# A change to a kernel

A Trainium2 kernel in raw Bass. Each change is traced through the code before it is run; then its result is given, and at the end why.

## The inputs

From the reference program:

~~~python
kernel_name = 'mk_flamingo_gated_d1_seqx_r8_82ab09'
~~~

The reference program's inputs, by name, type and shape:

~~~text
x: float32 [8, 128, 256]
ctx_2048: float32 [8, 128, 256]
g_xattn: float32 [1]
g_ffn: float32 [1]
L0_xattn_Wq: float32 [128, 128]
L0_xattn_bq: float32 [128]
L0_xattn_Wk: float32 [128, 128]
L0_xattn_bk: float32 [128]
L0_xattn_Wv: float32 [128, 128]
L0_xattn_bv: float32 [128]
L0_xattn_Wo: float32 [128, 128]
L0_xattn_bo: float32 [128]
L0_ffn_w_router: float32 [256, 32]
L0_ffn_corr_bias: float32 [32]
L0_ffn_gate_w: float32 [32, 256, 176]
L0_ffn_up_w: float32 [32, 256, 176]
L0_ffn_down_w: float32 [32, 176, 256]
L0_ffn_sh_gate_w: float32 [256, 352]
L0_ffn_sh_up_w: float32 [256, 352]
L0_ffn_sh_down_w: float32 [352, 256]
~~~

## The kernel

This version passes the check below. Parts that the changes do not touch are left out, as marked.

~~~python
from contextlib import ExitStack
import concourse.bass as bass
from concourse import mybir
F32 = mybir.dt.float32
F16 = mybir.dt.float16
I32 = mybir.dt.int32
U32 = mybir.dt.uint32
ALU = mybir.AluOpType
ACT = mybir.ActivationFunctionType
AXX = mybir.AxisListType.X
B, C, T = 8, 128, 256
NH, KC = 16, 8
# ... lines 13 to 15 left out
KT = T // 128
GROUPS, TOPG, TOPK = 8, 4, 6
SCALE = float(KC) ** -0.5
EPS = 1e-5
WS = 64.0
# ... lines 21 to 32 stand in the diff
SPARE = NE * CAP
NB = (N * TOPK + NE * 127) // 128
PAY = T + 2 * NE
DUMP = TOPK * N
SPARES = NB - N * TOPK // 128
# ... lines 38 to 41 left out
WD = 2 * 2 * T
WX = WW + WD
TABLE_STEPS = 12
# ... lines 45 to 51 stand in the diff
ACT_PADS = 8
# ... lines 53 to 63 stand in the diff
def use(job, n):
    return USES[slot(job)] * n + TURNS.index(job) // RING
def build(nc, x, ctx_in, g_xattn, g_ffn, Wq, bq, Wk, bk, Wv, bv, Wo, bo, w_router, corr_bias,
          gate_w, up_w, down_w, sh_gate_w, sh_up_w, sh_down_w, out):
    with ExitStack() as stack:
        def sb(name, shape, dt=F32):
            return stack.enter_context(nc.sbuf_tensor(name, shape, dt))
        def sem(name):
            return stack.enter_context(nc.semaphore(name))
# ... lines 73 to 80 left out
        bias = sb("bias", [128, 4])
        gates = sb("gates", [128, 2])
        tg = sb("tg", [128, 2])
        tg_ws = sb("tg_ws", [128, 1])
# ... lines 85 to 98 stand in the diff
        qk32 = sb("qk32", [128, 2, T])
        v32 = sb("v32", [128, KT, 128])
        qkh = sb("qkh", [128, 2, T], F16)
# ... lines 102 to 111 left out
        ring_w = wide[:, 0:WR * WX // 2].bitcast(F16)
        rD = sb("rD", [128, T])
        ob = sb("ob", [128, T])
# ... lines 115 to 122 stand in the diff
        pay16 = [pay[:, i, 0:T].bitcast(F16) for i in range(2)]
        xT32 = sb("xT32", [128, KT, 128])
        xT_room = sb("xT", [128, B * KT * 128])
        xT = xT_room[:, :].bitcast(F16).rearrange("p (b k a t) -> p b k a t", b=B, k=KT, a=2)
# ... lines 127 to 138 left out
        counting = sb("counting", [128, 2 * (NE + 1) + (B + 1) + 8 * NE + B + NE + SPARES + 10 * WB], I32)
# ... lines 140 to 189 left out
        ps = stack.enter_context(nc.psum_tensor("ps", [128, 8, 512], F32))
        def ring(job):
            s = slot(job)
            return ps[:, 2 * s:2 * s + 2, :].rearrange("p a b -> p (a b)")
        def od(par):
            return ps[:, 6 + par, :]
        filled = [sem(f"ring_filled{s}") for s in range(RING)]
        emptied = [sem(f"ring_emptied{s}") for s in range(RING)]
# ... lines 198 to 208 left out
        qkv0_ready = sem("qkv0_ready")
        qs0_filled = sem("qs0_filled")
        ks0_filled = sem("ks0_filled")
        stacks0_ready = sem("stacks0_ready")
        keys_kept = sem("keys_kept")
        tanh_done = sem("tanh_done")
# ... lines 215 to 226 stand in the diff
        rt_step = sem("rt_step")
        bias_filled = sem("bias_filled")
        w_in = [sem(f"w_in{i}") for i in range(RAW)]
# ... lines 230 to 276 left out
        def wait_filled(eng, job, n):
            eng.wait_ge(filled[slot(job)], use(job, n) + 1)
        def wait_emptied(eng, job, n):
            eng.wait_ge(emptied[slot(job)], use(job, n) + 1)
        def link(eng, semaphore, base, count):
            done = [0]
            def step(instruction):
                done[0] += 1
                assert done[0] <= count
                instruction.then_inc(semaphore, 1)
                eng.wait_ge(semaphore, base + done[0])
            return step
# ... lines 289 to 324 left out
        def has(kind, job):
            if job[0] == "A" or job == "NMT":
                return kind < B
            if job[0] == "B":
                return 1 <= kind <= B
            if job in ("PROJ", "QS", "KS"):
                return kind < B - 1
            return kind >= (3 if job == "RK" else 2)
        @block.sync
        def _(sp):
            for i, w in enumerate((Wq, Wk, Wv, Wo)):
                sp.dma_start(wnat[:, i, :], w).then_inc(consts_in, 16)
            for i, v in enumerate((bq, bk, bv, bo)):
                sp.dma_start(bias[:, i:i + 1], v.rearrange("(p a) -> p a", a=1)).then_inc(consts_in, 16)
# ... lines 339 to 384 left out
            for e in range(0, SP_PADS, 4):
                for i, row in enumerate(entries(mybir.EngineType.SP, pad_place, e, 4, SPARE)):
                    sp.dma_start(XS[bass.ds(row, 128)], filling[:, :]).then_inc(pads_sent, 16)
            sp.wait_ge(table_ready, 1)
            rows_sent(sp)
            for b in range(WB - 1):
                row = entry(mybir.EngineType.SP, row_of, b, SPARE + 128 * (SPARES - 1))
                sp.dma_start(bx[:, b, :], XS[bass.ds(row, 128)]).then_inc(bx_in[b], 16)
# ... lines 393 to 403 left out
            for b in range(B):
                sp.wait_ge(out_ready, b + 1)
                sp.dma_start(out[b], xs[:, b, :]).then_inc(out_done, 16)
# ... lines 407 to 410 left out
        def _(pool):
# ... lines 412 to 433 left out
            def split_low(p):
                pool.wait_ge(split_hi, p + 1)
                nc.gpsimd.tensor_tensor(qkl[:, :, :], qk32[:, :, :], qkh[:, :, :], ALU.subtract).then_inc(split_lo, 1)
# ... lines 437 to 445 left out
                nc.gpsimd.tensor_tensor(ctxv[:, 0:128], ctxb[:, b, 0:128], zeros[:, :], ALU.add).then_inc(ctx_placed, 1)
                nc.gpsimd.tensor_tensor(ctxv[:, 128:T], ctxb[:, b, 128:T], zeros[:, :], ALU.add).then_inc(ctx_placed, 1)
# ... lines 448 to 465 stand in the diff
                nc.gpsimd.tensor_tensor(high, x, no, ALU.add).then_inc(pay_step, 1)
                nc.gpsimd.tensor_tensor(slot_base[:, par:par + 1], first_slot[:, bass.ds(c, 1)], zeros[:, 0:1], ALU.add)\
                    .then_inc(pay_step, 1)
                pool.wait_ge(pay_step, 3 * c + 2)
                nc.gpsimd.tensor_tensor(low, x, high, ALU.subtract).then_inc(pay_step, 1)
            def send(c, par, ks=range(TOPK)):
# ... lines 472 to 476 left out
                for k in ks:
                    nc.gpsimd.indirect_dma_start(XS, bass.IndirectOffsetOnAxis(ap=place[:, par, k:k + 1], axis=0),
                                                 pay[:, par, :], None).then_inc(sent[par], 16)
            def low_tokens(n):
                wait_emptied(pool, "XT", n)
                nc.gpsimd.tensor_tensor(xT[:, n - 2, :, 1, :], xT32[:, :, :], xT[:, n - 2, :, 0, :], ALU.subtract)\
                    .then_inc(xT_lo, 1)
            def period(kind, n):
                par = kind % 2
                for job in POOL_TURNS:
                    if job == "context" and has(kind, "PROJ"):
                        wait_filled(pool, "PROJ", n)
                        place_ctx(n + 2)
                    elif job == "split" and has(kind, "PROJ"):
                        split_low(n + 1)
                    elif job == "xT" and has(kind, "XT"):
                        low_tokens(n)
                    elif job == "values" and 1 <= kind < B:
                        wait_emptied(pool, "PROJ", n - 1)
# ... lines 496 to 507 stand in the diff
            send(B - 1, (B - 1) % 2)
            def place_block(b, j, u, given):
# ... lines 510 to 515 left out
                nc.gpsimd.indirect_dma_start(PICKED, bass.IndirectOffsetOnAxis(ap=bid[:, j:j + 1], axis=0),
# ... lines 517 to 519 left out
        def _(act):
            act.dma_start(xs[:, :, :], x.rearrange("b p t -> p b t")).then_inc(x_in, 16)
            act.wait_ge(consts_in, 16 * 12)
            act.activation(tg[:, :], gates[:, :], ACT.Tanh).then_inc(tanh_done, 1)
            act.wait_ge(tanh_done, 1)
            act.activation(tg_ws[:, :], tg[:, 1:2], ACT.Copy, scale=1.0 / WS).then_inc(tanh_done, 1)
# ... lines 526 to 538 stand in the diff
                act.activation(kS[:, par, :, :], src.rearrange("p (j t) -> p j t", j=NJ), ACT.Identity,
                               bias=onesrow[:, 0:1]).then_inc(semaphore, 1)
            def keep_keys(par):
                act.activation(kB[:, :, :], kS[:, par, :, :], ACT.Copy).then_inc(keys_kept, 1)
            def exps(u, b, n, kind):
                wait_filled(act, f"B{u}", n)
                if not (kind == 1 and u < NP):
                    act.wait_ge(p_used, 4 * b + u // 2 - 1)
# ... lines 547 to 553 stand in the diff
            act.wait_ge(ks0_filled, 1)
            stack_k(ring("A0"), 0, stacks0_ready)
            act.wait_ge(stacks0_ready, 2)
            def scale_weights(r, i, kind):
                act.wait_ge(w_in[i], (r - i) * (48 // RAW) + 48)
                if kind > 0 or i > 1:
                    act.wait_ge(stored, (r - 1) * 32)
                act.activation(W[:, i % 2, :, 0, :], wraw[:, i, :, :, :].rearrange("p k a m -> p k (a m)"), ACT.Copy,
                               scale=WS).then_inc(w_hi, 1)
                act.activation(D[:, i % 2, :, 0, :], draw[:, i, :, :], ACT.Copy, scale=WS).then_inc(d_hi, 1)
            def keep_tokens(n, kind):
                c = n - 2
                token = ring("XT")[:, 0:256].rearrange("p (k t) -> p k t", k=KT)
                if kind > 2:
                    act.wait_ge(xT_lo, c)
                    wait_filled(act, "LG", n - 1)
                act.activation(xT32[:, :, :], token, ACT.Copy).then_inc(xT_ready, 1)
                act.activation(xT[:, c, :, 0, :], token, ACT.Copy).then_inc(emptied[slot("XT")], 1)
            def exp_logits(n, kind):
# ... lines 573 to 593 stand in the diff
                    elif job == "QS":
                        wait_filled(act, job, n)
                        if kind >= 1:
                            wait_emptied(act, "NMT", n - 1)
                        stack_q(ring(job), 1 - par, emptied[slot(job)])
                    elif job == "KS":
                        wait_filled(act, job, n)
                        if kind >= 1:
                            act.wait_ge(keys_kept, n)
                            wait_filled(act, "A7", n - 1)
                        stack_k(ring(job), 1 - par, emptied[slot(job)])
# ... lines 605 to 615 stand in the diff
                if not fresh:
                    act.wait_ge(y_done, i - 1)
                act.activation(hT[:, buf, 0, :, :], ps[0:MH, HT_BANK[buf], 0:256].rearrange("p (c t) -> p c t", c=2),
                               ACT.Copy).then_inc(hT_hi, 1)
            for i in range(2 * B):
                buf = i % 2
                if i == 2:
                    wait_filled(act, "XT", B + 1)
                    keep_tokens(B + 1, B + 1)
                if i == 3:
                    wait_filled(act, "LG", B + 1)
                    exp_logits(B + 1, B + 1)
                act.wait_ge(gu_done, i + 1)
# ... lines 629 to 634 stand in the diff
                    act.wait_ge(tb_step, 1)
                if PADS_AT <= i < PADS_AT + ACT_PADS:
                    e = SP_PADS + i - PADS_AT
                    row, = entries(mybir.EngineType.Activation, pad_place, e, 1, SPARE)
                    act.dma_start(XS[bass.ds(row, 128)], filling[:, :]).then_inc(more_pads_sent, 16)
            high(2 * B - 1, 1)
            def fetch(b, j, row):
                if since(b, WB):
                    act.wait_ge(bid_done, b - WB + 1)
                act.dma_start(bx[:, j, :], XS[bass.ds(row, 128)]).then_inc(bx_in[j], 16)
            def keep_xT(b, buf):
                if not until(b):
                    return
                loads = act.value_load(loads_of[0:1, bass.ds(b, 1)], min_val=16, max_val=16 * NE)
# ... lines 649 to 653 left out
                act.activation(bxT[:, buf, :, :, :],
                               ps[:, 6 + buf, :].bitcast(F16)[:, 0:512].rearrange("p (a k t) -> p a k t", a=2, k=KT),
                               ACT.Copy).then_inc(bxT_done, 1)
            def row(b):
                return entry(mybir.EngineType.Activation, row_of, b, SPARE + 128 * (SPARES - 1))
            def step(b, j, u, given):
                buf = j % 2
                keep_xT(b + 1, 1 - buf)
                if until(b + WB - 1):
                    given["row"] = row(b + WB - 1)
                if until(b):
                    act.wait_ge(bgu_done, b + 1)
                    if isinstance(b, int) and b >= 2:
                        act.wait_ge(bh_done, b - 1)
                    act.activation(bsg[:, buf, :], ps[:, buf, 0:M], ACT.Silu, scale=1.0 / WS).then_inc(bsilu_done, 1)
                if until(b + WB - 1):
                    fetch(b + WB - 1, (j + WB - 1) % WB, given["row"])
                if since(b, 1) and until(b - 1):
                    act.wait_ge(bhT_filled, b)
                    if since(b, 3):
                        act.wait_ge(by_filled, b - 1)
                    act.activation(bhT[:, 1 - buf, 0, :, :], ps[0:MH, 3 - buf, 0:256].rearrange("p (c t) -> p c t", c=2),
                                   ACT.Copy).then_inc(bhT_hi, 1)
# ... lines 677 to 681 left out
        def _(pe):
            def take(job, n, first=False):
                before = use(job, n)
                if not (isinstance(before, int) and before == 0):
                    pe.wait_ge(emptied[slot(job)], before)
# ... lines 687 to 691 left out
            def project(dst, par, b, semaphore):
# ... lines 693 to 697 left out
                last.then_inc(semaphore, 1)
            def stack_rows(dst, side, semaphore):
# ... lines 700 to 705 left out
                last.then_inc(semaphore, 1)
            pe.wait_ge(wt_ready, 1)
            pe.wait_ge(xn_ready, 1)
# ... lines 709 to 711 left out
            pe.matmul(od(1)[:, 0:1], wT[:, 3, :], bias[:, 2:3], start=True, stop=True).then_inc(bias_filled, 1)
# ... lines 713 to 716 left out
            pe.wait_ge(stacks0_ready, 2)
            def scores_max(u, n, kind, par):
                J, pair = divmod(u, 2)
                if u == 0 and kind > 0:
                    wait_emptied(pe, "KS", n - 1)
                    wait_emptied(pe, "QS", n - 1)
                out = ring(f"A{u}").rearrange("p (i s t) -> p i s t", i=2, s=KT)
                for tc in range(KT):
                    for i in range(2):
                        row = 32 * (2 * pair + i)
                        last = pe.matmul(out[:, i, tc, :], qS[row:row + 32, par, J, 128 * tc:128 * tc + 128],
                                         kS[row:row + 32, par, J, :], start=True, stop=True, tile_position=(row, 0))
                last.then_inc(filled[slot(f"A{u}")], 1)
            def scores_exp(u, n, par):
                J, pair = divmod(u, 2)
                if u == 0:
                    wait_emptied(pe, "NMT", n - 1)
                    pe.wait_ge(keys_kept, n)
                out = ring(f"B{u}").rearrange("p (i s t) -> p i s t", i=2, s=KT)
                for sc in range(KT):
                    for i in range(2):
                        row = 32 * (2 * pair + i)
                        last = pe.matmul(out[:, i, sc, :], kB[row:row + 32, J, 128 * sc:128 * sc + 128],
                                         q2S[row:row + 32, par, J, :], start=True, stop=True, tile_position=(row, 0))
                last.then_inc(filled[slot(f"B{u}")], 1)
            def weigh(J, n, kind, par):
# ... lines 743 to 749 left out
                for sc in range(KT):
                    first, end = J == 0 and sc == 0, J == NJ - 1 and sc == KT - 1
                    for g in range(NG):
                        rows = slice(32 * g, 32 * g + 32)
                        pe.matmul(od(par)[rows, 0:T], vM[:, par, sc, J, rows], Pb[:, (2 * J + g // 2) % NP, g % 2, sc, :],
                                  start=first, stop=end, skip_group_check=True, tile_position=(0, 32 * g))
                    for g in range(NG):
                        rows = slice(32 * g, 32 * g + 32)
                        last = pe.matmul(od(par)[rows, T:2 * T], onesM[:, J, rows],
# ... lines 759 to 761 left out
            def project_o(n):
                pe.wait_ge(o_step, O_STEPS * (n - 1))
# ... lines 764 to 770 stand in the diff
            def logits(n):
                pe.wait_ge(xT_ready, n - 1)
                for k in range(KT):
                    last = pe.matmul(ring("LG")[:, 0:NE], xT32[:, k, :], wr[:, k, :], start=(k == 0), stop=(k == KT - 1))
                last.then_inc(filled[slot("LG")], 1)
            def rank(c, dst, semaphore):
# ... lines 777 to 779 left out
                pe.matmul(dst[:, 0:NE], ones16[:, :], emsum[:, :], start=False, stop=True).then_inc(semaphore, 1)
            def period(kind, n):
                par = kind % 2
                for job in TURNS:
                    take(job, n)
                    s = slot(job)
                    if not has(kind, job):
                        pe.sem_inc(filled[s], 1)
                        pe.sem_inc(emptied[s], 1)
                        continue
                    if job[0] == "A":
                        scores_max(int(job[1]), n, kind, par)
                    elif job[0] == "B":
# ... lines 793 to 798 left out
                    elif job == "PROJ":
                        pe.wait_ge(xn_ready, n + 2)
# ... lines 801 to 811 left out
                    elif job == "NMT":
                        wait_emptied(pe, "A7", n)
# ... lines 814 to 863 left out
            for job in TURNS[:TURNS.index("LG") + 1]:
# ... lines 865 to 874 left out
                else:
                    pe.sem_inc(filled[slot(job)], 1)
                    pe.sem_inc(emptied[slot(job)], 1)
            wait_emptied(pe, "XT", B + 1)
            rank(B - 2, ps[:, RANK_BANK[0], :], rank_filled)
            shared(3)
            wait_emptied(pe, "LG", B + 1)
# ... lines 882 to 906 left out
            def step(b, j, u, given):
                buf = j % 2
                if u == 0:
                    given[0] = place_in_ring(b)
                turn_x(b + 1, (j + 1) % WB)
                if until(b):
                    pe.wait_ge(bxT_done, b + 1)
                    n = 0
                    for k in range(KT):
                        for a, w in ((0, 0), (0, 1), (1, 0)):
                            last = pe.matmul(ps[:, buf, 0:2 * M], bxT[:, buf, a, k, :],
                                             ring_w[:, bass.ds(given[u] + (2 * k + w) * 2 * M, 2 * M)],
                                             start=(n == 0), stop=(n == 5))
                            n += 1
                    last.then_inc(bgu_done, 1)
                if u + 1 < given["count"] and until(b + 1):
                    given[u + 1] = place_in_ring(b + 1)
                if u < 2 and since(b, 2):
                    given[u - 2] = place_in_ring(b - 2)
                if since(b, 1) and until(b - 1):
                    pe.wait_ge(bh_done, b)
                    for c in range(2):
                        last = pe.transpose(ps[0:MH, 3 - buf, 128 * c:128 * c + 128],
                                            bh[:, 1 - buf, MH * c:MH * c + MH], ident[:, :])
                    last.then_inc(bhT_filled, 1)
                if since(b, 2) and until(b - 2):
                    pe.wait_ge(bhT_done, b - 1)
                    n = 0
                    for c in range(2):
                        for a, w in ((0, 0), (0, 1), (1, 0)):
                            last = pe.matmul(ps[:, 4 + buf, 0:T], bhT[:, buf, a, c, :],
                                             ring_w[0:MH, bass.ds(given[u - 2] + (WW + (2 * c + w) * T), T)],
                                             start=(n == 0), stop=(n == 5))
                            n += 1
                    last.then_inc(by_filled, 1)
# ... lines 942 to 954 left out
        def _(dve):
            dve.memset(zeros[:, :], 0.0).then_inc(memsets, 1)
            for tile in (nmx[:, :, :, :, :], pick[:, :, :, :, :, :], onesM[:, :, :]):
# ... lines 958 to 963 stand in the diff
            dve.memset(delta[:, :, :], 0.0).then_inc(memsets, 1)
            dve.memset(place_of[:, 0:2], 0).then_inc(memsets, 1)
# ... lines 966 to 992 left out
            for b in range(B):
                dve.bn_stats(st[:, b, :], xs[:, b, :]).then_inc(ln1, 1)
            dve.wait_ge(ln1, B)
# ... lines 996 to 1030 stand in the diff
                if u == 0 and kind > 0:
                    wait_filled(dve, "NMT", n - 1)
                dve.tensor_reduce(nmx[:, :, J, 2 * pair:2 * pair + 2, ROW].rearrange("p c g -> p g c"),
                                  ring(f"A{u}").rearrange("p (i c s) -> p i c s", i=2, c=KT), AXX,
                                  ALU.max, negate=True).then_inc(emptied[slot(f"A{u}")], 1)
            def stack_maxima(n, par, kind):
                wait_filled(dve, "NMT", n)
                if kind > 1:
                    wait_filled(dve, "B7", n - 1)
                dve.tensor_tensor(q2S[:, par, :, :], ring("NMT").rearrange("p (j t) -> p j t", j=NJ), qS[:, par, :, :],
                                  ALU.add).then_inc(emptied[slot("NMT")], 1)
            def norm_o(n, par):
                dve.wait_ge(p_used, 4 * n)
                step = link(dve, o_step, O_STEPS * (n - 1), O_STEPS)
                step(dve.reciprocal(rD[:, :], od(par)[:, T:2 * T]))
# ... lines 1046 to 1079 stand in the diff
                by_groups = masked[:, 0, 0:NE].rearrange("p (g q) -> p g q", g=GROUPS)
                def choose(values, i):
                    dve.tensor_copy(unread[:, :], values[:, 0, 0:8])
                    step(dve.max(best8[:, i, :], values[:, 0, :]))
                    dve.tensor_copy(unread[:, :], best8[:, i, :])
                    step(dve.match_replace(values[:, 1, :], best8[:, i, :], values[:, 0, :], CHOSEN))
                if part == 0:
                    step(dve.tensor_scalar(rt[:, 0, :], el[:, :], 1.0, WS, ALU.add, ALU.mult))
# ... lines 1088 to 1095 left out
                elif part == 1:
                    choose(group, 0)
                    step(dve.tensor_scalar(barred, group[:, 1, 0:GROUPS], CHOSEN, -3.0e38, ALU.is_lt, ALU.mult))
                    step(dve.tensor_tensor(by_groups, choice.rearrange("p (g q) -> p g q", g=GROUPS),
                                           barred.unsqueeze(2).to_broadcast([128, GROUPS, NE // GROUPS]), ALU.add))
                else:
# ... lines 1102 to 1105 left out
                    step(dve.scalar_tensor_tensor(out=pay[:, par, T:T + NE], in0=chosen, scalar=CHOSEN, in1=score,
                                                  op0=ALU.is_equal, op1=ALU.mult))
                    step(dve.tensor_tensor_scan(pay[:, par, T + NE:PAY], ones[:, 0:NE], em16[:, :],
                                                slot_base[:, par:par + 1], ALU.mult, ALU.add))
            def dispatch(c, par):
                step = link(dve, dp_step, DISPATCH_STEPS * c + 1, DISPATCH_STEPS)
                step(dve.tensor_tensor(dp[:, 1, :], dp[:, 0, :], em16[:, :], ALU.mult))
# ... lines 1113 to 1116 left out
            def low_weights(r, i):
                par = i % 2
                dve.wait_ge(w_hi, r + 1)
                dve.scalar_tensor_tensor(out=W[:, par, :, 1, :], in0=wraw[:, i, :, :, :].rearrange("p k a m -> p k (a m)"),
                                         scalar=WS, in1=W[:, par, :, 0, :], op0=ALU.mult, op1=ALU.subtract).then_inc(w_lo, 1)
                dve.wait_ge(d_hi, r + 1)
                dve.scalar_tensor_tensor(out=D[:, par, :, 1, :], in0=draw[:, i, :, :], scalar=WS,
                                         in1=D[:, par, :, 0, :], op0=ALU.mult, op1=ALU.subtract).then_inc(w_lo, 1)
            def period(kind, n):
                par = kind % 2
# ... lines 1127 to 1143 stand in the diff
                        norm_x1(n, kind)
                    elif job == "places" and has(kind, "RK"):
                        wait_filled(dve, "RK", n)
                        dve.tensor_tensor(dp[:, 0, :], ring("RK")[:, 0:NE], first_row, ALU.add)\
                           .then_inc(emptied[slot("RK")], 1)
                        wait_emptied(dve, "RK", n)
                        dispatch(n - 3, 1 - par)
                    elif job[0:7] == "weights":
# ... lines 1152 to 1154 left out
                    elif job == "maxima" and has(kind, "NMT"):
                        stack_maxima(n, par, kind)
                    elif job == "route0" and has(kind, "LG"):
                        wait_emptied(dve, "LG", n)
                        route(0, n - 2, par)
                    elif job in ("route1", "route2") and has(kind, "RK"):
                        route(int(job[5]), n - 3, 1 - par)
                    elif job == "out" and has(kind, "B7"):
                        if kind > 1:
                            wait_filled(dve, "WO", n)
                        norm_o(n, 1 - par)
            periods(dve, period)
            def low(i, buf):
                dve.wait_ge(hT_hi, i + 1)
                dve.tensor_tensor(hT[:, buf, 1, :, :], ps[0:MH, HT_BANK[buf], 0:256].rearrange("p (c t) -> p c t", c=2),
                                  hT[:, buf, 0, :, :], ALU.subtract).then_inc(hT_lo, 1)
            def add(k):
                dve.wait_ge(y_done, 2 * k + 2)
                dve.scalar_tensor_tensor(out=xs[:, k, :], in0=ps[:, Y_BANK[k % 2], 0:T], scalar=tg_ws[:, 0:1],
                                         in1=xs[:, k, :], op0=ALU.mult, op1=ALU.add).then_inc(acc_done, 1)
            def shared(i):
                if i < 2 * B:
# ... lines 1177 to 1179 left out
                    dve.scalar_tensor_tensor(out=h[:, i % 2, :], in0=ps[:, GU_BANK[i % 2], M:2 * M], scalar=1.0 / WS,
                                             in1=sg[:, i % 2, :], op0=ALU.mult, op1=ALU.mult).then_inc(h_done, 1)
# ... lines 1182 to 1191 left out
            def make_table():
                dve.wait_ge(counts_filled, 1)
                n_e = ps[:, COUNT_BANK, 0:NE]
                step = link(dve, tb_step, 0, TABLE_STEPS + 2)
# ... lines 1196 to 1198 left out
                step(dve.tensor_tensor_scan(tb[:, 1, :], ones[:, 0:NE], tb[:, 0, :], zeros[:, 0:1], ALU.mult, ALU.add))
                b = number[:, 0:1]
                step(dve.scalar_tensor_tensor(out=tb[:, 2, :], in0=tb[:, 1, :], scalar=b, in1=ones[:, 0:NE],
                                              op0=ALU.is_le, op1=ALU.mult, accum_out=cols[:, 0:1]))
                step(dve.scalar_tensor_tensor(out=tb[:, 3, :], in0=tb[:, 1, :], scalar=b, in1=tb[:, 0, :],
                                              op0=ALU.is_le, op1=ALU.mult, accum_out=cols[:, 1:2]))
                step(dve.tensor_tensor(cols[:, 2:3], b, cols[:, 1:2], ALU.subtract))
                step(dve.tensor_scalar(cols[:, 3:4], cols[:, 2:3], 128.0, None, ALU.mult))
                step(dve.scalar_tensor_tensor(out=cols[:, 4:5], in0=cols[:, 0:1], scalar=float(CAP), in1=cols[:, 3:4],
                                              op0=ALU.mult, op1=ALU.add))
                step(dve.tensor_scalar(cols[:, 6:7], cols[:, 4:5], float(SPARE + 128 * (SPARES - 1)), None, ALU.min))
                for k in range(2):
                    step(dve.scalar_tensor_tensor(out=tb[:, 2, :], in0=tb[:, 1, :], scalar=b, in1=delta[:, k, :],
                                                  op0=ALU.is_le, op1=ALU.mult, accum_out=cols[:, 7 + k:8 + k]))
                dve.tensor_scalar(blocks_to[:, :], tb[0:1, 1, :], 1.0, None, ALU.add)
# ... lines 1214 to 1220 stand in the diff
            route(1, B - 2, (B - 2) % 2)
            route(2, B - 2, (B - 2) % 2)
            shared(2)
            wait_emptied(dve, "LG", B + 1)
# ... lines 1225 to 1234 left out
            row, weights, expert = (ps[0:1, RANK_BANK[1], 128 * k:128 * k + 128] for k in range(3))
            dve.tensor_scalar(loads_of[:, :], expert, 1.0, 16.0, ALU.add, ALU.mult)
            dve.tensor_copy(row_of[:, :], row)
            dve.tensor_copy(place_of[:, 2:130], weights)
# ... lines 1239 to 1242 left out
            def step(b, j, u, given):
                buf = j % 2
                if until(b):
                    expert = entry(mybir.EngineType.DVE, expert_of, b, NE - 1)
                    dve.wait_ge(bsilu_done, b + 1)
                    dve.scalar_tensor_tensor(out=bh[:, buf, :], in0=ps[:, buf, M:2 * M],
                                             scalar=bx[:, j, bass.ds(expert + T, 1)], in1=bsg[:, buf, :],
                                             op0=ALU.mult, op1=ALU.mult).then_inc(bh_done, 1)
                    if since(b, WB):
                        dve.wait_ge(placed[j], (b - j) * (16 // WB))
                    dve.tensor_copy(bid[:, j:j + 1], bx[:, j, bass.ds(expert + (T + NE), 1)]).then_inc(bid_done, 1)
                if since(b, 1) and until(b - 1):
                    dve.wait_ge(bhT_hi, b)
                    dve.tensor_tensor(bhT[:, 1 - buf, 1, :, :], ps[0:MH, 3 - buf, 0:256].rearrange("p (c t) -> p c t", c=2),
                                      bhT[:, 1 - buf, 0, :, :], ALU.subtract).then_inc(bhT_done, 1)
                if since(b, 2) and until(b - 2):
                    dve.wait_ge(by_filled, b)
                    dve.tensor_scalar(by[:, (j - 2) % WB, :], ps[:, 4 + buf, 0:T], 1.0 / WS, None, ALU.mult)\
                       .then_inc(by_done, 1)
            dve.wait_ge(acc_done, B)
            blocks(dve, step)
            for b in range(B):
                picked = parts[b]
                if b in PE_SUMS:
                    dve.wait_ge(pe_summed, PE_SUMS.index(b) + 1)
                    dve.scalar_tensor_tensor(out=xs[:, b, :], in0=ps[:, SUM_BANK[b], 0:T], scalar=tg[:, 1:2],
                                             in1=xs[:, b, :], op0=ALU.mult, op1=ALU.add).then_inc(out_ready, 1)
# ... lines 1270 to 1275 left out
                dve.scalar_tensor_tensor(out=xs[:, b, :], in0=picked[:, 0:T], scalar=tg[:, 1:2], in1=xs[:, b, :],
                                         op0=ALU.mult, op1=ALU.add).then_inc(out_ready, 1)
# ... lines 1278 to 1295 left out
~~~

## The check

Each version is built for the chip and then run in the instruction-level simulator with its race detector on. The run must end, and the outputs must be finite and agree with the reference within bounds. A version can fail by a data race, a semaphore race, a deadlock, NaN or inf, wrong values, a read of memory that it has not written, or a refusal by the build. The simulator fills memory that was never written with NaN and refuses most reads of bytes that still belong to an earlier tile. The race detector takes semaphore waits and drains, with what follows from them, as order. Queue order serves between TensorE's matmuls and transposes, except in the row-tile case below; on another engine it does not order a compute instruction's write after an earlier compute instruction's read, whatever the distance. It also counts as data races, when nothing orders them, two engines on one PSUM bank and 32-partition quadrant, reads included; two matmuls from different row tiles of one tiling mode into one bank and quadrant; and two Pool instructions in which different Q7 cores both read or both write the same 16 partitions, the cores being counted from each operand's start partition. A wait on an engine's compute instruction covers its earlier compute instructions. Most reads of SBUF or PSUM bytes last written under another tensor's name are refused, padding included.

## Change 1, to the kernel above

~~~diff
--- before.py
+++ after.py
@@ -21,12 +21,9 @@
 ROW = 3 * KC
 ROUTE_STEPS = (7, 4, 5)
 ROUTED = sum(ROUTE_STEPS)
-RSQRT_STEPS = 11
-ROOT_STEPS = 9
 O_STEPS = 2
-X1_STEPS = 4
+X1_STEPS = 2
 TOP, CHOSEN = 3.3e38, 3.2e38
-RSQRT_C = -2.0 ** 13
 DISPATCH_STEPS = 4
 N = B * C
 CAP = N + 128
@@ -45,7 +42,8 @@
 PE_SUMS = (2, 4, 6)
 SUM_BANK = {2: 6, 4: 7, 6: 2}
 EARLY = 2 * NJ * NG * T // (WX // 2)
-PACK_AT = ["PROJ", "B2", "A5", "B5"]
+ACT_TURNS = ["next x", "B0", "B1", "weights0", "WO", "weights1", "B2", "square", "PROJ", "XT", "B3",
+         "KS", "LG", "QS", "weights2", "B4", "B5", "weights3", "B6", "B7", "keep"]
 PADS_AT = 4
 GU_BANK, HT_BANK, Y_BANK = (1, 3), (5, 6), (0, 7)
 RANK_BANK, COUNT_BANK = (2, 4), 2
@@ -53,11 +51,11 @@
 SP_PADS = NE - ACT_PADS
 RING = 3
 NP = 4
-TURNS = ["A0", "A1", "A2", "WO", "PROJ", "B0", "A3", "B1", "A4", "B2", "XT", "A5", "B3", "KS", "A6", "B4", "A7", "RK",
-         "B5", "NMT", "LG", "QS", "B6", "B7"]
-POOL_TURNS = ["values", "split", "context", "row", "send0", "send1", "xT", "send2"]
-DVE_TURNS = ["weights0", "next x", "A0", "A1", "A2", "residual", "norm", "A3", "split", "A4", "weights1", "route1",
-             "A5", "A6", "route2", "places", "A7", "weights2", "maxima", "weights3", "route0", "out"]
+TURNS = ["B0", "B1", "A0", "A1", "WO", "B2", "PROJ", "A2", "A3", "A4", "XT", "B3", "A5",
+         "KS", "LG", "QS", "A6", "B4", "A7", "B5", "RK", "NMT", "B6", "B7"]
+POOL_TURNS = ["values", "root", "split", "context", "row", "send0", "send1", "send2", "xT"]
+DVE_TURNS = ["A0", "A1", "weights0", "residual", "route1", "norm", "A2", "A3", "A4", "weights1", "A5",
+         "route2", "A6", "A7", "weights2", "places", "route0", "weights3", "maxima", "out"]
 USES = [len(TURNS[s::RING]) for s in range(RING)]
 def slot(job):
     return TURNS.index(job) % RING
@@ -85,14 +83,15 @@
         wr = sb("wr", [128, KT, NE])
         corr = sb("corr", [128, NE])
         corr_ws = sb("corr_ws", [128, NE])
-        bias_o = sb("bias_o", [128, 1])
         xs = sb("xs", [128, B, T])
         st = sb("st", [128, B, 6])
         mv = sb("mv", [128, B, 2])
         ve = sb("ve", [128, B])
-        r0 = sb("r0", [128, B])
-        r1 = sb("r1", [128, B])
-        rstd = sb("rstd", [128, B, 1])
+        rstd = sb("rstd", [128, B])
+        shift = sb("shift", [128, B])
+        minus_half = sb("minus_half", [128, B])
+        eps = sb("eps", [128, 1])
+        bias_og = sb("bias_og", [128, 1])
         xnb = sb("xnb", [128, 2, T])
         ctxb = sb("ctxb", [128, B + 1, T])
         ctxv = sb("ctxv", [128, T])
@@ -115,8 +114,8 @@
         wo_t = sb("wo_t", [128, T])
         st2 = sb("st2", [128, 6])
         ve2 = sb("ve2", [128, 1])
+        squares = sb("squares", [128, T])
         s0 = sb("s0", [128, 2])
-        s1 = sb("s1", [128, 1])
         xc = sb("xc", [128, T])
         xn2 = sb("xn2", [128, T])
         pay = sb("pay", [128, 2, PAY])
@@ -215,12 +214,17 @@
         ln1 = sem("ln1")
         xn_ready = sem("xn_ready")
         split_hi = sem("split_hi")
+        qk_kept = sem("qk_kept")
         split_lo = sem("split_lo")
         v_masked = sem("v_masked")
         p_used = sem("p_used")
         o_step = sem("o_step")
         x1_step = sem("x1_step")
         rs_step = sem("rs_step")
+        squared = sem("squared")
+        rooted = sem("rooted")
+        rstd_ready = sem("rstd_ready")
+        bias_ready = sem("bias_ready")
         xT_ready = sem("xT_ready")
         xT_lo = sem("xT_lo")
         sig_exp = sem("sig_exp")
@@ -448,18 +452,26 @@
             pool.wait_ge(ctx_in_s, 16)
             place_ctx(0)
             nc.gpsimd.memset(vM[:, :, :, :, :], 0.0).then_inc(pool_zeroed, 1)
+            pool.wait_ge(ln1, 2 * B + 1)
+            nc.gpsimd.tensor_tensor(rstd[:, :], ve[:, :], minus_half[:, :], ALU.pow).then_inc(rstd_ready, 1)
             pool.wait_ge(setup_done, 2)
             pool.wait_ge(pool_zeroed, 1)
-            pool.wait_ge(qkv0_ready, 3)
+            pool.wait_ge(qkv0_ready, 1)
             split_low(0)
             mask_v(0)
             pool.wait_ge(proj0_filled, 1)
             place_ctx(1)
+            def root(c):
+                pool.wait_ge(squared, c + 1)
+                nc.gpsimd.tensor_tensor(ve2[:, :], ve2[:, :], eps[:, :], ALU.add).then_inc(rooted, 1)
+                pool.wait_ge(rs_step, c)
+                pool.wait_ge(rooted, 2 * c + 1)
+                nc.gpsimd.tensor_tensor(s0[:, 0:1], ve2[:, :], minus_half[:, 0:1], ALU.pow).then_inc(rooted, 1)
             def fill_row(n, par):
                 c = n - 2
                 if not isinstance(n, int) or n > 3:
                     pool.wait_ge(sent[par], (c - par) * (8 * TOPK))
-                pool.wait_ge(rs_step, ROOT_STEPS * (c + 1))
+                pool.wait_ge(rs_step, c + 1)
                 no = zeros[:, :].unsqueeze(1).to_broadcast([128, KT, 128])
                 high, low = (pay16[par][:, T * i:T * i + T].rearrange("p (k t) -> p k t", k=KT) for i in range(2))
                 x = xn2[:, :].rearrange("p (k t) -> p k t", k=KT)
@@ -496,12 +508,15 @@
                         if kind > 1:
                             pool.wait_ge(p_used, 4 * (n - 1))
                         mask_v(par)
+                    elif job == "root" and has(kind, "WO"):
+                        root(n - 2)
                     elif job == "row" and has(kind, "WO"):
                         fill_row(n, par)
                     elif job[0:4] == "send" and has(kind, "RK"):
                         k = 2 * int(job[4])
                         send(n - 3, 1 - par, range(k, k + 2))
             periods(pool, period)
+            root(B - 1)
             fill_row(B + 1, (B + 1) % 2)
             send(B - 2, (B - 2) % 2)
             low_tokens(B + 1)
@@ -526,13 +541,20 @@
             act.wait_ge(wt_filled, 1)
             act.activation(wT[:, :, :], ring("A0")[:, 0:512].rearrange("p (a b) -> p a b", a=4), ACT.Copy)\
                .then_inc(wt_ready, 1)
-            def evacuate_qkv(src, semaphore, each):
+            def norm_x(b, par):
+                act.activation(xnb[:, par, :], xs[:, b, :], ACT.Identity, bias=shift[:, b:b + 1] if isinstance(b, int)
+                               else shift[:, bass.ds(b, 1)], scale=rstd[:, b:b + 1] if isinstance(b, int)
+                               else rstd[:, bass.ds(b, 1)]).then_inc(xn_ready, 1)
+            act.wait_ge(ln1, 2 * B + 2)
+            norm_x(0, 0)
+            def evacuate_qkv(src, semaphore, p):
                 for i in range(2):
                     ins = act.activation(qk32[:, i, :], src[:, i * T:(i + 1) * T], ACT.Identity, bias=bias[:, i:i + 1])
-                    if each:
-                        ins.then_inc(semaphore, 1)
+                ins.then_inc(qk_kept, 1)
                 act.activation(v32[:, :, :], src[:, 512:768].rearrange("p (a b) -> p a b", a=KT), ACT.Copy)\
                    .then_inc(semaphore, 1)
+                act.wait_ge(qk_kept, p + 1)
+                act.activation(qkh[:, :, :], qk32[:, :, :], ACT.Copy).then_inc(split_hi, 1)
             def stack_q(src, par, semaphore):
                 act.activation(qS[:, par, :, :], src.rearrange("p (j t) -> p j t", j=NJ), ACT.Copy).then_inc(semaphore, 1)
             def stack_k(src, par, semaphore):
@@ -547,7 +569,7 @@
                 act.activation(Pb[:, u % NP, :, :, :], ring(f"B{u}").rearrange("p (i s t) -> p i s t", i=2, s=KT), ACT.Exp,
                                scale=SCALE).then_inc(emptied[slot(f"B{u}")], 1)
             act.wait_ge(proj0_filled, 1)
-            evacuate_qkv(ring("A1"), qkv0_ready, True)
+            evacuate_qkv(ring("A1"), qkv0_ready, 0)
             act.wait_ge(qs0_filled, 1)
             act.wait_ge(setup_done, 2)
             stack_q(ring("B0"), 0, stacks0_ready)
@@ -573,21 +595,49 @@
                 if kind > 2:
                     act.wait_ge(rt_step, ROUTED * (n - 3) + 1)
                 act.activation(el[:, :], ring("LG")[:, 0:NE], ACT.Exp, scale=-1.0).then_inc(emptied[slot("LG")], 1)
+            def add_bias(n):
+                c = n - 2
+                wait_filled(act, "WO", n)
+                if not isinstance(n, int) or n > 2:
+                    act.wait_ge(x1_step, X1_STEPS * c - 1)
+                act.activation(wo_t[:, :], ring("WO")[:, 0:T], ACT.Identity, bias=bias_og[:, 0:1], scale=tg[:, 0:1])\
+                   .then_inc(emptied[slot("WO")], 1)
+            def square(n):
+                c = n - 2
+                act.wait_ge(x1_step, X1_STEPS * (c + 1))
+                act.wait_ge(rooted, 2 * c)
+                act.activation(squares[:, :], xc[:, :], ACT.Square, scale=T ** -1.5, accum_out=ve2[:, :]).then_inc(squared, 1)
+            act.wait_ge(bias_ready, 1)
             def period(kind, n):
                 par = kind % 2
-                for job in TURNS:
-                    if job in PACK_AT[:4 if kind < B else 2 if kind == B else 0]:
-                        i = PACK_AT.index(job)
-                        scale_weights(n * 4 + i, i, kind)
-                    if not has(kind, job):
+                for job in ACT_TURNS:
+                    if job[0:7] == "weights":
+                        i = int(job[7])
+                        if kind < B or kind == B and i < 2:
+                            scale_weights(n * 4 + i, i, kind)
                         continue
-                    if job[0] == "B":
+                    if job == "keep":
+                        if kind < B:
+                            if kind > 0:
+                                wait_emptied(act, "KS", n - 1)
+                                wait_filled(act, "B7", n)
+                            keep_keys(par)
+                        continue
+                    if not has(kind, {"next x": "PROJ", "square": "WO"}.get(job, job)):
+                        continue
+                    if job == "next x":
+                        norm_x(n + 1, 1 - par)
+                    elif job == "WO":
+                        add_bias(n)
+                    elif job == "square":
+                        square(n)
+                    elif job[0] == "B":
                         exps(int(job[1]), n - 1, n, kind)
                     elif job == "PROJ":
                         wait_filled(act, job, n)
                         act.wait_ge(v_masked, 8 * (n + 1))
                         act.wait_ge(split_lo, n + 1)
-                        evacuate_qkv(ring(job), emptied[slot(job)], False)
+                        evacuate_qkv(ring(job), emptied[slot(job)], n + 1)
                     elif job == "XT":
                         wait_filled(act, job, n)
                         keep_tokens(n, kind)
@@ -605,11 +655,6 @@
                     elif job == "LG":
                         wait_filled(act, job, n)
                         exp_logits(n, kind)
-                if kind < B:
-                    if kind > 0:
-                        wait_emptied(act, "KS", n - 1)
-                        wait_filled(act, "B7", n)
-                    keep_keys(par)
             periods(act, period)
             def high(i, buf, fresh=False):
                 act.wait_ge(hT_filled, i + 1)
@@ -629,6 +674,9 @@
                 if i >= 2:
                     act.wait_ge(h_done, i - 1)
                 act.activation(sg[:, buf, :], ps[:, GU_BANK[buf], 0:M], ACT.Silu, scale=1.0 / WS).then_inc(silu_done, 1)
+                if i == 0:
+                    add_bias(B + 1)
+                    square(B + 1)
                 if i >= 1:
                     high(i - 1, 1 - buf, i < 3)
                 if i == PADS_AT:
@@ -764,7 +812,7 @@
                 pe.matmul(ring("WO")[:, 0:T], wT[:, 3, :], ob[:, :], start=True, stop=True)\
                   .then_inc(filled[slot("WO")], 1)
             def turn_tokens(n):
-                pe.wait_ge(rs_step, ROOT_STEPS * (n - 1))
+                pe.wait_ge(rs_step, n - 1)
                 for k in range(KT):
                     last = pe.transpose(ring("XT")[:, 128 * k:128 * k + 128], xn2[:, 128 * k:128 * k + 128], ident[:, :])
                 last.then_inc(filled[slot("XT")], 1)
@@ -958,6 +1006,8 @@
                 dve.memset(tile, 0.0).then_inc(memsets, 1)
             dve.memset(filling[:, :], 0.0).then_inc(memsets, 1)
             dve.memset(ctxb[:, B, :], 0.0).then_inc(memsets, 1)
+            dve.memset(minus_half[:, :], -0.5)
+            dve.memset(eps[:, :], EPS)
             dve.memset(ones[:, :], 1.0).then_inc(memsets, 1)
             dve.memset(ones16[:, :], 1.0).then_inc(memsets, 1)
             dve.memset(pk[64:128, :, WW:WX], 0.0).then_inc(memsets, 1)
@@ -996,35 +1046,16 @@
             for b in range(B):
                 dve.bn_aggr(mv[:, b, :], st[:, b, :]).then_inc(ln1, 1)
             dve.wait_ge(ln1, 2 * B)
-            def inverse_root(step, v, w):
-                bits = [a.bitcast(I32) for a in w]
-                step(dve.tensor_scalar(bits[1], v.bitcast(I32), 1, None, ALU.logical_shift_right))
-                step(dve.tensor_scalar(bits[0], bits[1], -1.0, 1597463007.0, ALU.mult, ALU.add))
-                c = 1.0
-                for _ in range(3):
-                    step(dve.tensor_tensor(w[1], w[0], w[0], ALU.mult))
-                    step(dve.tensor_tensor(w[1], w[1], v, ALU.mult))
-                    step(dve.scalar_tensor_tensor(out=w[0], in0=w[1], scalar=-3.0 * c * c, in1=w[0], op0=ALU.add,
-                                                  op1=ALU.mult))
-                    c = -2.0 * c * c * c
-                assert c == RSQRT_C
-            step = link(dve, ln1, 2 * B, 2 + RSQRT_STEPS)
-            step(dve.tensor_scalar(ve[:, :], mv[:, :, 1], EPS, None, ALU.add))
-            inverse_root(step, ve[:, :], (r0[:, :], r1[:, :]))
-            step(dve.tensor_scalar(rstd[:, :, 0], r0[:, :], 1.0 / RSQRT_C, None, ALU.mult))
-            def norm_x(b, par):
-                dve.tensor_scalar(xnb[:, par, :], xs[:, b, :], mv[:, b, 0:1], rstd[:, b, 0:1], ALU.subtract, ALU.mult)\
-                   .then_inc(xn_ready, 1)
-            def split(p):
-                dve.tensor_copy(qkh[:, :, :], qk32[:, :, :]).then_inc(split_hi, 1)
-            norm_x(0, 0)
+            dve.tensor_scalar(ve[:, :], mv[:, :, 1], EPS, None, ALU.add).then_inc(ln1, 1)
+            dve.wait_ge(rstd_ready, 1)
+            dve.scalar_tensor_tensor(out=shift[:, :], in0=mv[:, :, 0], scalar=-1.0, in1=rstd[:, :], op0=ALU.mult,
+                                     op1=ALU.mult).then_inc(ln1, 1)
             dve.wait_ge(consts_in, 16 * 12)
             dve.tensor_scalar(corr_ws[:, :], corr[:, :], 1.0 / WS, None, ALU.mult)
             dve.wait_ge(bias_filled, 1)
-            dve.tensor_scalar(bias_o[:, :], od(1)[:, 0:1], bias[:, 3:4], None, ALU.add)
+            dve.wait_ge(tanh_done, 2)
+            dve.tensor_scalar(bias_og[:, :], od(1)[:, 0:1], bias[:, 3:4], tg[:, 0:1], ALU.add, ALU.mult).then_inc(bias_ready, 1)
             dve.wait_ge(pool_zeroed, 1)
-            dve.wait_ge(qkv0_ready, 2)
-            split(0)
             def maxima(u, n, kind):
                 J, pair = divmod(u, 2)
                 wait_filled(dve, f"A{u}", n)
@@ -1046,34 +1077,18 @@
                 step(dve.tensor_tensor(ob[:, :], od(par)[:, 0:T], rD[:, :], ALU.mult))
             def residual(n):
                 c = n - 2
-                wait_filled(dve, "WO", n)
+                wait_emptied(dve, "WO", n)
                 step = link(dve, x1_step, X1_STEPS * c, X1_STEPS)
-                dve.tensor_scalar(wo_t[:, :], ring("WO")[:, 0:T], bias_o[:, 0:1], tg[:, 0:1], ALU.add, ALU.mult)\
-                   .then_inc(emptied[slot("WO")], 1)
-                wait_emptied(dve, "WO", n)
                 step(dve.scalar_tensor_tensor(out=xs[:, c, :], in0=wo_t[:, :], scalar=1.0, in1=xs[:, c, :],
                                               op0=ALU.mult, op1=ALU.add, accum_out=st2[:, 0:1]))
                 step(dve.tensor_scalar(xc[:, :], xs[:, c, :], float(T), st2[:, 0:1], ALU.mult, ALU.subtract))
-                step(dve.scalar_tensor_tensor(out=wo_t[:, :], in0=xc[:, :], scalar=1.0, in1=xc[:, :], op0=ALU.mult,
-                                              op1=ALU.mult, accum_out=st2[:, 1:2]))
-                step(dve.tensor_scalar(ve2[:, :], st2[:, 1:2], 1.0 / T ** 3, EPS, ALU.mult, ALU.add))
             def norm_x1(n, kind):
                 c = n - 2
                 if kind > 2:
                     wait_filled(dve, "XT", n - 1)
                 dve.wait_ge(pay_step, 3 * c)
-                step = link(dve, rs_step, ROOT_STEPS * c, ROOT_STEPS)
-                step(dve.tensor_scalar(s1[:, :].bitcast(I32), ve2[:, :].bitcast(I32), 1, None, ALU.logical_shift_right))
-                step(dve.tensor_scalar(s0[:, 0:1].bitcast(I32), s1[:, :].bitcast(I32), -1.0, 1597463007.0, ALU.mult,
-                                       ALU.add))
-                scale = 1.0
-                for i in range(3):
-                    root, better = s0[:, i % 2:i % 2 + 1], s0[:, 1 - i % 2:2 - i % 2]
-                    step(dve.tensor_scalar(s1[:, :], root, root, ve2[:, 0:1], ALU.mult, ALU.mult))
-                    step(dve.tensor_scalar(better, s1[:, :], -3.0 * scale * scale, root, ALU.add, ALU.mult))
-                    scale = -2.0 * scale * scale * scale
-                assert scale == RSQRT_C
-                step(dve.tensor_scalar(xn2[:, :], xc[:, :], s0[:, 1:2], 1.0 / (RSQRT_C * T), ALU.mult, ALU.mult))
+                dve.wait_ge(rooted, 2 * c + 2)
+                dve.tensor_scalar(xn2[:, :], xc[:, :], s0[:, 0:1], 1.0 / T, ALU.mult, ALU.mult).then_inc(rs_step, 1)
             def route(part, c, par):
                 step = link(dve, rt_step, c * ROUTED + sum(ROUTE_STEPS[:part]), ROUTE_STEPS[part])
                 score, choice, barred = rt[:, 1, :], rt[:, 2, :], rt[:, 9, 0:GROUPS]
@@ -1127,17 +1142,6 @@
                 for job in DVE_TURNS:
                     if job[0] == "A" and has(kind, job):
                         maxima(int(job[1]), n, kind)
-                    elif job == "next x" and has(kind, "PROJ"):
-                        if kind > 0:
-                            wait_filled(dve, "PROJ", n - 1)
-                        norm_x(n + 1, 1 - par)
-                    elif job == "split" and has(kind, "PROJ"):
-                        wait_emptied(dve, "PROJ", n)
-                        if kind > 0:
-                            wait_emptied(dve, "KS", n - 1)
-                        else:
-                            dve.wait_ge(stacks0_ready, 2)
-                        split(n + 1)
                     elif job == "residual" and has(kind, "WO"):
                         residual(n)
                     elif job == "norm" and has(kind, "WO"):
@@ -1214,7 +1218,6 @@
                 step(dve.tensor_scalar(before_end[:, :, 0:10], block_of, tb[0:1, 1, NE - 1:NE], 16.0, ALU.is_lt, ALU.mult))
                 step(dve.tensor_reduce(before_end[:, :, 10], before_end[:, :, 0:10], AXX, ALU.add))
             shared(0)
-            dve.wait_ge(tanh_done, 2)
             residual(B + 1)
             norm_x1(B + 1, B + 1)
             shared(1)
~~~

### Trace

1. Diff, in order.
 - Constants: `X1_STEPS` 4→2, root steps dropped. `ACT_TURNS` is new; `TURNS`, `POOL_TURNS` and `DVE_TURNS` are reordered, so ring slots (PSUM bank pairs 0-1, 2-3, 4-5) move.
 - Buffers: `rstd` [128,B], `shift`, `minus_half`, `eps`, `bias_og`, `squares`; out go `bias_o`, `r0`, `r1`, `s1`.
 - Semaphores: `qk_kept`, `squared`, `rooted`, `rstd_ready`, `bias_ready`.
 - Pool: `pow` for `rstd`; `root(c)` on `ve2`, `s0`; `rs_step` is one per token block.
 - ACT: `norm_x`, the `qkh` copy, `add_bias`, `square`, own job order, tail calls at `i == 0`.
 - PE: `turn_tokens` waits `n - 1`.
 - DVE: the Newton chains, `norm_x` and `split` leave; `residual` and `norm_x1` shrink.

2. Slots. New indices: B0 0, B1 1, A0 2, A1 3, WO 4, B2 5, PROJ 6, A2 7, A3 8, A4 9, XT 10, B3 11, A5 12, KS 13, LG 14, QS 15, A6 16, B4 17, A7 18, B5 19, RK 20, NMT 21, B6 22, B7 23. There are 24, eight per slot, so `use` still counts correctly.
 The setup phase borrows rings by name: weights in A0 (slot 0 before, now 2), the first projection in A1 (1, now 0), first QS in B0 (2, now 0). Does QS0 overwrite the projection while ACT still reads `src[:, 512:768]`? PE's stack needs `qkl`, written by `split_low(0)` after `split_hi` 1. ACT raises `split_hi` after the `v32` read, and a wait on an engine's compute instruction covers its earlier compute instructions. PE's wait is left out, but its input `qkl` cannot exist sooner. KS0 in slot 2 follows the weights' evacuation through `wt_ready`. Closed.

3. Startup. `ln1` goes B, 2B, 2B+1 (`ve`), 2B+2 (`shift`). Pool waits 2B+1; the memsets of `minus_half` and `eps` carry no increment but precede `ve` on DVE, so this wait covers them. DVE waits `rstd_ready` 1, and ACT waits 2B+2, which carries `rstd` along. Identity gives rstd·x − mean·rstd, the old result. Pool's wait needs only DVE work before `shift`; no cycle shows in printed lines. `bias_og` waits `bias_filled` and `tanh_done` 2; ACT waits `bias_ready`. The value tg·(od+bias) plus tg·WO matches the old product.

4. `xnb`. Period n writes b=n+1 into slot `1 - par`. For n=1, slot 0 was read by the first projection, which ACT closed with `proj0_filled`. For n=4, b=5 replaces b=3, read by PROJ 2, whose fill ACT awaited in period 2. The removed DVE wait on PROJ n−1 is not needed. `xs[:, c, :]` is rewritten by `residual(c+2)` after `wait_emptied(dve, "WO", n)`, an ACT instruction later than `norm_x(c)`. Closed.

5. `qk32`, `qkh`. The second Identity raises `qk_kept`: p=0 gives 1, period n gives n+2, and ACT waits p+1. Next overwrite: `split_lo, n + 1` covers Pool's reads. PE's reads of the old `qkh` finish before KS and QS n−1 fill, both awaited by ACT earlier; for n=0, `qs0_filled` and `ks0_filled`. This replaces DVE's removed KS wait. `qkv0_ready` 3→1 agrees with one increment, on `v32`.

6. Residual and root counts.
 - c=0: ACT writes `wo_t`, empties WO; DVE raises `x1_step` 1, 2; `square` waits 2 and writes `ve2`; Pool waits `squared` 1, adds eps (`rooted` 1), pow (`rooted` 2); DVE waits 2.
 - c=3: `add_bias` waits 2·3−1=5, exactly the previous first residual step, the only reader of `wo_t`. `square` waits 8 and `rooted` 6, so the previous pow has read `ve2`. Pool waits `rs_step` 3 before rewriting `s0`.
 - c=B−1=7: `root(B - 1)` waits `squared` 8, from ACT's tail.
 Scale T^-1.5 squared gives T^-3, and `xn2` divides by T: right values.

7. DVE no longer waits on its own `xn2` write. Can the next `residual` overwrite `xc` while `norm_x1` still reads it? Its WO wait descends from PE's WO, which follows PE's XT of the previous period, which waited `rs_step`. ACT's read of `xc` is closed by `rooted`. `squares` rewrites: ACT waits `rooted` 2c, which descends from the earlier `squared`. `xn2` readers: XT n−1 and `pay_step, 3 * c`. Closed.

8. Cycle search, period n≥3. PE B0, B1 need last period's NMT, keys and B6. A0, A1 feed DVE; WO needs `o_step` from the previous `out`; ACT `WO` follows `weights0`; DVE residual; ACT B2 (slot 2 freed by A0), `square`; Pool `root`; DVE `norm`; PE XT. PROJ needs A1 emptied and `norm_x` of this period. A2 takes slot 1 after WO; A4 takes slot 0 after PROJ, whose evacuation needs the previous period's `split_lo` and this period's `values`. KS follows XT, needing `split`, which Pool runs after `root`. A6 follows KS, B4 follows LG, A7 follows QS; ACT has KS, LG, QS in that order. B7 takes slot 2 after RK, emptied by `places`, behind `weights2`, which ACT reaches before B4. `weights3` follows B5. No cycle. Within the periods, Pool's later `xT` only serves the next XT.
 The placement of `weigh` lies in lines left out, so its share cannot be checked; `exps` conditions themselves keep their order.

9. `kB` and `kS`: `keep` stays last with its KS and B7 waits. `stack_k` waits `keys_kept, n` and A7 n−1; `stack_q` waits NMT n−1. Weight buffers: ACT piece r waits `(r - 1) * 32`, met by the stores of piece r−2, which follow DVE's piece r−2; for i=2 that is `weights0`, before it in DVE's order. Fine.

10. Tail. ACT at `i == 0` emits Silu before `add_bias`, so DVE `shared(0)` can precede `residual(B + 1)`. `square` then blocks ACT until that residual. A cycle would need `shared(0)` to wait for `high(0)`; its remaining lines are left out, while ACT itself does `high` only from `i >= 1`. WO moves to bank 2, XT and LG stay at 2 and 4, so the rank banks remain guarded by the XT and LG waits. Slot 0's last real user in period B is B0, so bank 1 frees earlier than before.

11. Legality. ACT with scale and bias as [128,1] operands and an accumulator output is stated by the Trainium skill (ScalarE: Activation LUTs). Pool touches only SBUF operands from partition 0. Whether Pool's tensor-tensor accepts `pow`, the Trainium skill does not say; this remains the open risk, along with the left-out tail lines.

12. Weighing: no race, lost count or wrong scale survives. The riskiest new access is `square` overwriting `ve2`, closed by `act.wait_ge(rooted, 2 * c)`; next is the shared startup slot, closed by `split_hi` coming after the `v32` read. The version is expected to pass, with `pow` on Pool and the unseen tail as the residual doubt.

Verdict before the run: it passes the check (chance of passing: 70 in 100).

### Result

The version passed the check. It also gave the right result on a Trainium2 chip.

## Why change 1 passed

A near version deadlocked:

~~~text
DeadlockException: Deadlock detected!
simulate(): machine quiescent with 17 timeline(s) still parked — deadlock:
  core 0 I-1105: parked on SemWait { wait: SyncWait { sync_type: semaphore, id: 117, ant_name: Some("qkv0_ready"), wait_mode: sem_ge_imm, wait_value: Some(3), wait_reg: None }, receive_overhead_ns: 8 }
  core 0 I-1790: parked on SemWait { wait: SyncWait { sync_type: semaphore, id: 118, ant_name: Some("qs0_filled"), wait_mode: sem_ge_imm, wait_value: Some(1), wait_reg: None }, receive_overhead_ns: 4 }
[cut]
~~~

From that version to this one:

~~~diff
--- before.py
+++ after.py
@@ -43,6 +43,6 @@
 SUM_BANK = {2: 6, 4: 7, 6: 2}
 EARLY = 2 * NJ * NG * T // (WX // 2)
-ACT_TURNS = ["next x", "WO", "weights0", "PROJ", "B0", "square", "B1", "weights1", "B2", "XT", "weights2", "B3", "KS", "B4",
-             "weights3", "B5", "LG", "QS", "B6", "B7", "keep"]
+ACT_TURNS = ["next x", "B0", "B1", "weights0", "WO", "weights1", "B2", "square", "PROJ", "XT", "B3",
+         "KS", "LG", "QS", "weights2", "B4", "B5", "weights3", "B6", "B7", "keep"]
 PADS_AT = 4
 GU_BANK, HT_BANK, Y_BANK = (1, 3), (5, 6), (0, 7)
@@ -52,9 +52,9 @@
 RING = 3
 NP = 4
-TURNS = ["A0", "A1", "A2", "WO", "PROJ", "B0", "A3", "B1", "A4", "B2", "XT", "A5", "B3", "KS", "A6", "B4", "A7", "RK",
-         "B5", "NMT", "LG", "QS", "B6", "B7"]
-POOL_TURNS = ["values", "root", "split", "context", "row", "send0", "send1", "xT", "send2"]
-DVE_TURNS = ["weights0", "A0", "A1", "A2", "residual", "norm", "A3", "A4", "weights1", "route1",
-             "A5", "A6", "route2", "places", "A7", "weights2", "maxima", "weights3", "route0", "out"]
+TURNS = ["B0", "B1", "A0", "A1", "WO", "B2", "PROJ", "A2", "A3", "A4", "XT", "B3", "A5",
+         "KS", "LG", "QS", "A6", "B4", "A7", "B5", "RK", "NMT", "B6", "B7"]
+POOL_TURNS = ["values", "root", "split", "context", "row", "send0", "send1", "send2", "xT"]
+DVE_TURNS = ["A0", "A1", "weights0", "residual", "route1", "norm", "A2", "A3", "A4", "weights1", "A5",
+         "route2", "A6", "A7", "weights2", "places", "route0", "weights3", "maxima", "out"]
 USES = [len(TURNS[s::RING]) for s in range(RING)]
 def slot(job):
@@ -457,5 +457,5 @@
             pool.wait_ge(setup_done, 2)
             pool.wait_ge(pool_zeroed, 1)
-            pool.wait_ge(qkv0_ready, 3)
+            pool.wait_ge(qkv0_ready, 1)
             split_low(0)
             mask_v(0)
~~~

The easiest place to break was the startup count on `qkv0_ready`. The old `evacuate_qkv` put an increment on each of the two Identity activations under `each`, plus one on the `v32` copy, so Pool's wait for 3 was met. The new function raises the passed semaphore once, on `v32`; the second Identity raises `qk_kept`, and the `qkh` copy raises `split_hi`. The line that keeps this right is `pool.wait_ge(qkv0_ready, 1)`.

The near version kept `pool.wait_ge(qkv0_ready, 3)`. Its message shows I-1105 parked on `qkv0_ready` for 3, likely Pool, since the printed code has that wait only there. `split_low(0)` then never writes `qkl`, and the first stack, whose own wait is left out, likely cannot run. I-1790, parked on `qs0_filled` for 1, matches ACT's `act.wait_ge(qs0_filled, 1)`.

The rule is in the code: a wait can pass only if the increments reach its value. The turn lists also differ between the two versions; the message blames none of them, and no run of the near version's lists with the corrected wait is shown.

One increment is enough: `split_low` itself waits `split_hi`, and the `v32` increment covers the `v32` that `mask_v(0)` reads. The race detector's and the chip's passes are separate results, both good.

The trace in hindsight. Step 5 decided it: "`qkv0_ready` 3→1 agrees with one increment, on `v32`", the very count on which the near version hung. The closing step ranked `square` on `ve2` and the startup slot above that count, though both do close. Steps 2, 8, 9 and 10 rested partly on left-out lines: PE's startup wait, the place of `weigh`, the increments of `stored`, and the tail's remaining lines. Step 11's doubt about `pow` on Pool is settled by the result, in the simulator and on the chip. The tail doubt is settled for this version.

To carry over. When a change moves or drops increments inside a helper that takes the semaphore as an argument, recount the increments of every call and compare them with each wait on that semaphore, the one-off startup waits on other engines included.
